# A change to a kernel

A Trainium2 kernel in raw Bass. Each change is traced through the code before it is run; then its result is given, and at the end why.

## The kernel

This version passes the check below. Parts that the changes do not touch are left out, as marked.

~~~python
from collections import namedtuple
from contextlib import ExitStack
import numpy as np
import concourse.bass as bass
from concourse import mybir
F32 = mybir.dt.float32
BF16 = mybir.dt.bfloat16
I32 = mybir.dt.int32
U32 = mybir.dt.uint32
ALU = mybir.AluOpType
ACT = mybir.ActivationFunctionType
AX = mybir.AxisListType
P = 128
B = 8
T = 256
D = 256
C = D // P
TT = T // P
N = B * T
H = 16
# ... lines 21 to 24 left out
EPS = 1e-5
MASKED = -1e30
BANK = 512
W_COLS = 9984
DH16 = D // H
HB = 64
# ... lines 31 to 33 left out
XK = CTX + T
# ... lines 35 to 37 left out
CAP = 320
E3 = 8
LOGITS = 32
# ... lines 41 to 46 left out
def columns(parts):
    at, out = 0, {}
    for name, n in parts:
        out[name] = (at, n)
        at += n
    return out
CONST = columns([("ident", 128), ("causal", 128), ("causal_t", 128), ("block", 128), ("tri", 128), ("ones", 128),
# ... lines 54 to 57 left out
_MHA = [("wq", C * D), ("wk", C * D), ("wv", C * D), ("wo", C * D), ("bq", C), ("bk", C), ("bv", D), ("bo", D),
        ("bk_even", C), ("bk_odd", C)]
SCAN = columns([("wx", C * P), ("wd", C * P), ("wg", C * P), ("bx", 1), ("bd", 1), ("bg", 1), ("a_log", 16),
                ("b", 16), ("c0", 16), ("d", 1)])
SCAN_COLS = sum(n for _, n in SCAN.values())
PACK = [
    columns([("wq", C * D), ("bq", C), ("nat", C * 1024), ("nat_b", 512), ("write1", C * 192), ("write2", C * 192),
             ("read", C * 384), ("wo", C * D), ("bo", D), ("mem_scale", H), ("decay", H), ("kv_gate", 1), ("decay_rows", 3)]),
    columns(_XATT),
# ... lines 67 to 73 stand in the diff
    columns([("wout", 4 * D), ("bo", D), ("scan", 4 * SCAN_COLS)]),
    columns(_MHA),
    columns([("gate", C * LOGITS)]),
]
def part(image, table, name, chunks=None):
    at, n = table[name]
    v = image[:, at:at + n]
    return v.rearrange("p (c n) -> p c n", c=chunks) if chunks else v
def tail_dve(nc, S, dve, meanwhile=None):
    for tt in range(TT):
        nc.vector.bn_stats(S.bst[:, tt, :], S.ysb[:, tt, :])
    dve.drain()
    for tt in range(TT):
        last = nc.vector.bn_aggr(S.mv[:, tt, :], S.bst[:, tt, :])
    last.then_inc(S.ln_stat, 1)
# ... lines 89 to 94 left out
    for tt in range(TT):
        last = nc.vector.tensor_scalar(S.yn[:, tt, :], S.ysb[:, tt, :], S.mv[:, tt, 0:1], S.rstd[:, tt:tt + 1],
                                       ALU.subtract, ALU.mult)
    last.then_inc(S.yn_ready_pe, 1)
    dve.drain().then_inc(S.yn_ready_pool, 1)
def pool_rstd(nc, S, pool):
    pool.wait_ge(S.ln_stat, 1)
    pool.sem_inc(S.ln_stat, -1)
    nc.gpsimd.tensor_scalar(S.rstd[:], S.mv[:, :, 1], EPS, None, ALU.add)
    pool.drain()
    nc.gpsimd.tensor_tensor(S.rstd[:], S.rstd[:], part(S.const, CONST, "neg_half")[:, 0:TT], ALU.pow)\
        .then_inc(S.ln_rstd, 1)
def tail_pool(nc, S, pool, b):
    pool_rstd(nc, S, pool)
    pool.wait_ge(S.yn_ready_pool, 1)
    pool.sem_inc(S.yn_ready_pool, -1)
    nc.gpsimd.tensor_copy(S.x_nat[:, bass.ds(b * TT, TT), :], S.yn[:]).then_inc(S.yn_free, 1)
def tail_pe(nc, S, pe, slot):
    pe.wait_ge(S.yn_ready_pe, 1)
    pe.sem_inc(S.yn_ready_pe, -1)
    for c in range(C):
        for tt in range(TT):
            last = nc.tensor.transpose(S.O[:, slot, (c * TT + tt) * P:(c * TT + tt + 1) * P],
                                       S.yn[:, tt, c * P:(c + 1) * P], S.ident)
    last.then_inc(S.yt_full, 1)
def tail_act(nc, S, act, slot, b):
    act.wait_ge(S.yt_full, 1)
    act.sem_inc(S.yt_full, -1)
    act.sem_inc(S.yn_free, 1)
    nc.scalar.activation(S.x_t[:, :, bass.ds(b * T, T)],
                         S.O[:, slot, :].rearrange("p (c t) -> p c t", c=C), ACT.Copy).then_inc(S.o_free[slot], 1)
def pool_residual(nc, S, pool, b, bias=None):
# ... lines 127 to 132 left out
        for tt in range(TT):
            last = nc.gpsimd.tensor_tensor(S.xres[:, tt, :], S.x_nat[:, bass.ds(b * TT + tt, 1), :].rearrange("p a d -> p (a d)"), bias, ALU.add)
        last.then_inc(S.xres_ready, 1)
def dve_output(nc, S, dve, slot, meanwhile=None):
    dve.wait_ge(S.y_full, 1)
    dve.sem_inc(S.y_full, -1)
    dve.wait_ge(S.xres_ready, 1)
    dve.sem_inc(S.xres_ready, -1)
    nc.vector.tensor_tensor(S.ysb[:], S.O[:, slot, :].rearrange("p (t d) -> p t d", t=TT), S.xres[:], ALU.add)\
        .then_inc(S.o_free[slot], 1)
    dve.drain().then_inc(S.xres_free, 1)
    tail_dve(nc, S, dve, meanwhile)
def sync_x(nc, S, sp, b):
    sp.wait_ge(S.xc_free, 1)
    sp.sem_inc(S.xc_free, -1)
    sp.dma_start(S.xc[:, :, 1:1 + T], S.x_t[:, :, bass.ds(b * T, T)]).then_inc(S.xc_ready, 16)
# ... lines 149 to 158 left out
def keep_warm(nc, S, out, n):
    for _ in range(n):
        nc.tensor.matmul(out, S.ident, S.ctx_t[:, 0, 0:BANK], start=True, stop=True)
def settle(engine, mark, total):
    engine.wait_ge(mark, total)
    engine.sem_inc(mark, -total)
def cross16(nc, S, k, scale):
    W, TB, M = S.arena[k % 2], PACK[k], S.marks
    used = sum(n for _, n in TB.values())
    NK = B * CTX
    with ExitStack() as ctx:
        def sb(name, shape, dt=F32):
            return ctx.enter_context(nc.sbuf_tensor(f"{name}_{k}", shape, dt))
# ... lines 172 to 181 left out
        ysb = sb("ysb_own", [P, 2, TT, D])
        bst = sb("bst_own", [P, 2, TT, 6])
        mv = sb("mv_own", [P, 2, TT, 2])
        rstd = sb("rstd_own", [P, 2, TT])
# ... lines 186 to 210 left out
        def _(pe):
# ... lines 212 to 221 left out
            def keys(t):
# ... lines 223 to 227 left out
            def values(pair):
# ... lines 229 to 302 left out
            def transposed(b):
                pe.wait_ge(M.yn_ready, b + 1)
                y = S_y if b < B - 1 else S_q
                for c in range(C):
                    for tt in range(TT):
                        last = nc.tensor.transpose(y[:, (c * TT + tt) * P:(c * TT + tt + 1) * P],
                                                   S.x_nat[:, b * TT + tt, c * P:(c + 1) * P], S.ident)
                last.then_inc(M.yt_full, 1)
# ... lines 311 to 379 left out
            def transposed(b):
                act.wait_ge(M.yt_full, b + 1)
                y = S_y if b < B - 1 else S_q
                nc.scalar.activation(S.x_t[:, :, b * T:(b + 1) * T], y.rearrange("p (c t) -> p c t", c=C), ACT.Copy)\
                    .then_inc(M.xt_done, 1)
# ... lines 385 to 410 left out
        def _(dve):
# ... lines 412 to 436 left out
            def normalised(b):
                dve.wait_ge(M.rstd_ready, b + 1)
                for tt in range(TT):
                    last = nc.vector.tensor_scalar(S.x_nat[:, b * TT + tt, :], ysb[:, b % 2, tt, :], mv[:, b % 2, tt, 0:1],
                                                   rstd[:, b % 2, tt:tt + 1], ALU.subtract, ALU.mult)
                last.then_inc(M.yn_ready, 1)
# ... lines 443 to 449 left out
            def values(pair):
# ... lines 451 to 498 left out
                nc.gpsimd.tensor_tensor(rstd[:, b % 2, :], rstd[:, b % 2, :], part(S.const, CONST, "neg_half")[:, 0:TT], ALU.pow)\
# ... lines 500 to 503 left out
def causal16(nc, S, k, scale):
    W, TB, M = S.arena[k % 2], PACK[k], S.marks
    used = sum(n for _, n in TB.values())
    with ExitStack() as ctx:
        def sb(name, shape, dt=F32):
            return ctx.enter_context(nc.sbuf_tensor(f"{name}_{k}", shape, dt))
# ... lines 510 to 519 left out
        ysb = sb("ysb_own", [P, 2, TT, D])
        bst = sb("bst_own", [P, 2, TT, 6])
        mv = sb("mv_own", [P, 2, TT, 2])
        rstd = sb("rstd_own", [P, 2, TT])
# ... lines 524 to 534 left out
        def _(sp):
            def keys(b):
# ... lines 537 to 770 left out
            def transposed(b):
                act.wait_ge(M.yt_full, b + 1)
                y = S_y if b < B - 1 else S_q
                nc.scalar.activation(S.x_t[:, :, b * T:(b + 1) * T], y.rearrange("p (c t) -> p c t", c=C), ACT.Copy)\
                    .then_inc(M.xt_done, 1)
# ... lines 776 to 838 left out
            def normalised(b):
                dve.wait_ge(M.rstd_ready, b + 1)
                for tt in range(TT):
                    last = nc.vector.tensor_scalar(S.x_nat[:, b * TT + tt, :], ysb[:, b % 2, tt, :], mv[:, b % 2, tt, 0:1],
                                                   rstd[:, b % 2, tt:tt + 1], ALU.subtract, ALU.mult)
                last.then_inc(M.yn_ready, 1)
# ... lines 845 to 888 left out
                nc.gpsimd.tensor_tensor(rstd[:, b % 2, :], rstd[:, b % 2, :], part(S.const, CONST, "neg_half")[:, 0:TT], ALU.pow)\
# ... lines 890 to 894 left out
    W, TB, M = S.arena[k % 2], PACK[k], S.marks
    used = sum(n for _, n in TB.values())
    with ExitStack() as ctx:
        def sb(name, shape, dt=F32):
            return ctx.enter_context(nc.sbuf_tensor(f"{name}_{k}", shape, dt))
# ... lines 900 to 1118 left out
            def transposed(b):
                act.wait_ge(M.yt_full, b + 1)
                nc.scalar.activation(S.x_t[:, :, b * T:(b + 1) * T], S_y.rearrange("p (c t) -> p c t", c=C), ACT.Copy)\
                    .then_inc(M.xt_done, 1)
# ... lines 1123 to 1182 left out
            def normalised(b):
                dve.wait_ge(M.rstd_ready, b + 1)
                for tt in range(TT):
                    last = nc.vector.tensor_scalar(S.x_nat[:, b * TT + tt, :], S.ysb[:, tt, :], S.mv[:, tt, 0:1],
                                                   S.rstd[:, tt:tt + 1], ALU.subtract, ALU.mult)
                last.then_inc(M.yn_ready, 1)
# ... lines 1189 to 1219 left out
                nc.gpsimd.tensor_tensor(S.rstd[:], S.rstd[:], part(S.const, CONST, "neg_half")[:, 0:TT], ALU.pow)\
# ... lines 1221 to 1225 left out
    W, TB, M = S.arena[k % 2], PACK[k], S.marks
# ... lines 1227 to 1231 left out
        at = [(i, name) for i in range(-AHEAD, B + 4) for name, of in jobs.items() if 0 <= i + of < B]
# ... lines 1233 to 1237 left out
        def sb(name, shape, dt=F32):
            return ctx.enter_context(nc.sbuf_tensor(f"{name}_{k}", shape, dt))
# ... lines 1240 to 1255 left out
        gate = scratch(TT * H).rearrange("p (t h) -> p t h", t=TT)
# ... lines 1257 to 1268 left out
        ysb = sb("ysb_own", [P, 2, TT, D])
        bst = sb("bst_own", [P, 2, TT, 6])
        mv = sb("mv_own", [P, 2, TT, 2])
        rstd = sb("rstd_own", [P, 2, TT])
# ... lines 1273 to 1610 left out
            def transposed(b):
                mixed_full()
                y = S_y if b < B - 1 else S_q
                nc.scalar.activation(S.x_t[:, :, b * T:(b + 1) * T], y.rearrange("p (c t) -> p c t", c=C), ACT.Copy)\
                    .then_inc(M.yb_done, 1)
# ... lines 1616 to 1726 left out
            def normalised(b):
                dve.wait_ge(M.rstd_ready, b + 1)
                for tt in range(TT):
                    last = nc.vector.tensor_scalar(S.x_nat[:, b * TT + tt, :], ysb[:, b % 2, tt, :], mv[:, b % 2, tt, 0:1],
                                                   rstd[:, b % 2, tt:tt + 1], ALU.subtract, ALU.mult)
                last.then_inc(M.yn_ready, 1)
# ... lines 1733 to 1746 left out
            nc.vector.tensor_tensor(weigh[:], part(S.const, CONST, "sel").rearrange("p (j h) -> p j h", j=RT),
                                    lam[:].unsqueeze(1).to_broadcast([P, RT, H]), ALU.mult)
# ... lines 1749 to 1810 left out
                    nc.gpsimd.tensor_tensor(rstd[:, b % 2, :], rstd[:, b % 2, :], part(S.const, CONST, "neg_half")[:, 0:TT], ALU.pow)\
# ... lines 1812 to 1820 left out
def perceiver(nc, S, k, contexts):
    W, TB, M = S.arena[k % 2], PACK[k], S.marks
# ... lines 1823 to 1840 left out
        at = PERCEIVER_JOBS.index(name)
        return job_at[b, at // 3, at % 3] + 1
    with ExitStack() as ctx:
        def sb(name, shape, dt=F32):
            return ctx.enter_context(nc.sbuf_tensor(f"{name}_{k}", shape, dt))
        q_t = [spare[:, 0:HP * T].rearrange("p (h t) -> p h t", h=HP), sb("q_t", [P, HP, T])[:]]
        at = HP * T
# ... lines 1848 to 1859 left out
        prob = sb("prob", [P, 2, 2, XK])
# ... lines 1861 to 2011 left out
        def _(act):
# ... lines 2013 to 2058 left out
            def spread(m):
                act.wait_ge(M.o_full, m + 1)
                nc.scalar.activation(recb[:, m % 2, :], S_o[:, T:2 * T], ACT.Copy).then_inc(M.recb_sb, 1)
# ... lines 2062 to 2088 left out
        def _(dve):
# ... lines 2090 to 2142 left out
            def normalised(b):
                dve.wait_ge(M.rstd_ready, b + 1)
                for tt in range(TT):
                    last = nc.vector.tensor_scalar(S.x_nat[:, b * TT + tt, :], S.ysb[:, tt, :], S.mv[:, tt, 0:1],
                                                   S.rstd[:, tt:tt + 1], ALU.subtract, ALU.mult)
                last.then_inc(M.yn_ready, 1)
# ... lines 2149 to 2206 left out
        def _(pool):
            neg_half = part(S.const, CONST, "neg_half")
# ... lines 2209 to 2213 left out
            def spread(m):
                pool.wait_ge(M.rec_ready, m + 1)
                nc.gpsimd.tensor_copy(rec_rows[:, m % 2, :, :].rearrange("p q (i d) -> p (q i) d", i=2),
                                      rec[:, m % 2, :, :].rearrange("p q i -> p (q i)").unsqueeze(2).to_broadcast([P, 2 * TT, XD]))\
                    .then_inc(M.rows_ready, 1)
            def rstd(b):
# ... lines 2220 to 2255 left out
        last = nc.tensor.transpose(S.O[:, 0, i * P:(i + 1) * P], logits_t[:, i * P:(i + 1) * P], S.ident)
# ... lines 2257 to 2265 left out
def dve_top(nc, S, dve, gate, prob, top, index, index_f, pick, n, experts):
    NT = B * TT
    for tt in range(NT):
        nc.vector.max(top[:, tt, :], prob[:, tt, :])
    dve.drain()
    for tt in range(NT):
# ... lines 2272 to 2275 left out
    each = [P, NT, experts]
    for j in range(n):
        nc.vector.tensor_tensor(pick[:, :, j, :], part(S.const, CONST, "iota")[:, 0:experts].unsqueeze(1).to_broadcast(each),
                                index_f[:, :, j:j + 1].to_broadcast(each), ALU.is_equal)
# ... lines 2280 to 2287 left out
def moe_silu(nc, S, k):
    W, TB = S.arena[k % 2], PACK[k]
    E, FC, NT = 8, 2, B * TT
    with ExitStack() as ctx:
        def sb(name, shape, dt=F32):
            return ctx.enter_context(nc.sbuf_tensor(f"{name}_{k}", shape, dt))
        prob = sb("prob", [P, NT, E])
        total = sb("total", [P, NT])
        shared_gate = sb("shared_gate", [P, NT])
        top = sb("top", [P, NT, 8])
        index = sb("index", [P, NT, 8], U32)
        index_f = sb("index_f", [P, NT, 8])
        pick = sb("pick", [P, NT, 2, E])
        gate = sb("gate", [P, NT, E])
        gate_b = sb("gate_b", [P, TT, E])
        shared_b = sb("shared_b", [P, TT])
        hid = sb("hid", [P, 2, FC * T])
# ... lines 2305 to 2311 left out
        def _(pe):
# ... lines 2313 to 2316 left out
            def hidden(e, b):
# ... lines 2318 to 2325 left out
            def outputs(src, w, slot):
                pe.wait_ge(S.o_free[slot], 1)
                pe.sem_inc(S.o_free[slot], -1)
                for tt in range(TT):
                    for f in range(FC):
                        last = nc.tensor.matmul(S.O[:, slot, tt * D:(tt + 1) * D], src[:, f * T + tt * P:f * T + (tt + 1) * P],
                                                w[:, f, :], start=(f == 0), stop=(f == FC - 1))
                last.then_inc(S.o_full, 1)
# ... lines 2334 to 2346 left out
            def tail():
                pe.wait_ge(S.o_free[0], 1)
                pe.sem_inc(S.o_free[0], -1)
                tail_pe(nc, S, pe, 0)
# ... lines 2351 to 2368 left out
        def _(act):
# ... lines 2370 to 2377 left out
            def silu(e):
                act.wait_ge(S.h_full, 1)
                act.sem_inc(S.h_full, -1)
                if e < E:
                    act.wait_ge(S.hid_free, 1)
                    act.sem_inc(S.hid_free, -1)
                    nc.scalar.activation(hid[:, e % 2, :], S.R[:, e % 2, 0:FC * T], ACT.Silu).then_inc(S.r_free[e % 2], 1)
                    act.drain().then_inc(S.h_ready, 1)
                else:
                    nc.scalar.activation(sg[:], S.R[:, e % 2, 0:FC * T], ACT.Silu).then_inc(S.r_free[e % 2], 1)
# ... lines 2388 to 2402 left out
        def _(dve):
            each = [P, NT, E]
# ... lines 2405 to 2410 left out
            nc.vector.tensor_tensor(in_fours(prob), logits[:, :, :, 0:E],
                                    total[:].rearrange("p (j i) -> p j i", j=4).unsqueeze(3).to_broadcast([P, 4, 4, E]), ALU.subtract).then_inc(S.o_free[0], 1)
# ... lines 2413 to 2424 left out
            def batch(b):
# ... lines 2426 to 2428 left out
                for e in range(E):
# ... lines 2430 to 2435 left out
                    last.then_inc(S.o_free[(e + 1) % 2], 1)
# ... lines 2437 to 2441 left out
                nc.vector.tensor_tensor(sg[:], sg[:], S.R[:, (E + 1) % 2, 0:FC * T], ALU.mult).then_inc(S.r_free[(E + 1) % 2], 1)
# ... lines 2443 to 2445 left out
                for tt in range(TT):
                    last = nc.vector.scalar_tensor_tensor(S.ysb[:, tt, :], S.O[:, 1, tt * D:(tt + 1) * D], shared_b[:, tt:tt + 1],
                                                          S.ysb[:, tt, :], ALU.mult, ALU.add)
                last.then_inc(S.o_free[1], 1)
                dve.drain()
                tail_dve(nc, S, dve)
            with dve.Fori(0, B) as b:
                batch(b)
        @block.gpsimd
        def _(pool):
# ... lines 2456 to 2464 stand in the diff
        prob = sb("prob", [P, NT, E])
        top = sb("top", [P, NT, 8])
# ... lines 2467 to 2560 stand in the diff
            dve.drain().then_inc(S.max_ready, 1)
            dve.wait_ge(S.p_ready, 1)
            dve.sem_inc(S.p_ready, -1)
            nc.vector.tensor_scalar(prob[:], prob[:], 1.0, None, ALU.add)
# ... lines 2565 to 2602 stand in the diff
        def sb(name, shape, dt=F32):
            return ctx.enter_context(nc.sbuf_tensor(f"{name}_{k}", shape, dt))
        rhs_i = sb("rhs_i", [P, C, D])
        rhs_q = sb("rhs_q", [P, C, D])
        col_scale = sb("col_scale", [P, 2])
        col_inv = sb("col_inv", [P, 2])
        unround = sb("unround", [P, 1])
        row_scale = sb("row_scale", [P, 4, TT])
        row_inv = sb("row_inv", [P, TT])
        rows_i = sb("rows_i", [P, 2, TT, D])
        rows_q = sb("rows_q", [P, 2, C, T])
        ysb = sb("ysb_own", [P, 2, TT, D])
        bst = sb("bst_own", [P, TT, 6])
        mv = sb("mv_own", [P, 2, TT, 2])
        rstd = sb("rstd_own", [P, 2, TT])
# ... lines 2618 to 2622 left out
        def _(pe):
# ... lines 2624 to 2632 left out
            def product(b):
                pe.wait_ge(M.rows_ready, b + 1)
                if b >= 2:
                    pe.wait_ge(M.y_read, b - 1)
# ... lines 2637 to 2640 left out
                last.then_inc(M.y_full, 1)
            def transposed(b):
                pe.wait_ge(M.yn_ready, b + 1)
                if b >= 2:
                    pe.wait_ge(M.xt_done, b - 1)
# ... lines 2646 to 2649 left out
                last.then_inc(M.yt_full, 1)
# ... lines 2651 to 2657 left out
            last.then_inc(M.k_full, 1)
# ... lines 2659 to 2673 left out
        def _(act):
            def rows(b):
                act.wait_ge(M.t_full, b + 1)
                if b >= 2:
                    act.wait_ge(M.y_full, b - 1)
                nc.scalar.activation(rows_q[:, b % 2, :, :].rearrange("p c t -> p (c t)"), S.T[:, b % 2, :], ACT.Identity,
                                     bias=unround[:, 0:1]).then_inc(M.rows_ready, 1)
            def transposed(b):
                act.wait_ge(M.yt_full, b + 1)
                nc.scalar.activation(S.x_t[:, :, b * T:(b + 1) * T], S.R[:, b % 2, 0:BANK].rearrange("p (c t) -> p c t", c=C), ACT.Copy)\
                    .then_inc(M.xt_done, 1)
# ... lines 2685 to 2695 left out
        def _(dve):
# ... lines 2697 to 2705 left out
            def result(b):
                dve.wait_ge(M.y_full, b + 1)
                for tt in range(TT):
                    last = nc.vector.scalar_tensor_tensor(ysb[:, b % 2, tt, :], S.O[:, b % 2, tt * D:(tt + 1) * D], row_scale[:, b % 4, tt:tt + 1],
                                                          S.x_nat[:, b * TT + tt, :], ALU.mult, ALU.add)
                last.then_inc(M.y_read, 1)
# ... lines 2712 to 2718 left out
            def normalised(b):
                dve.wait_ge(M.rstd_ready, b + 1)
                for tt in range(TT):
                    last = nc.vector.tensor_scalar(S.x_nat[:, b * TT + tt, :], ysb[:, b % 2, tt, :], mv[:, b % 2, tt, 0:1],
                                                   rstd[:, b % 2, tt:tt + 1], ALU.subtract, ALU.mult)
                last.then_inc(M.yn_ready, 1)
# ... lines 2725 to 2777 left out
                nc.gpsimd.tensor_tensor(rstd[:, b % 2, :], rstd[:, b % 2, :], part(S.const, CONST, "neg_half")[:, 0:TT], ALU.pow)\
                    .then_inc(M.rstd_ready, 1)
            settle(pool, M.ln_stat, B)
def selective_scan(nc, S, k):
    W, TB, M = S.arena[k % 2], PACK[k], S.marks
    spare = S.arena[(k + 1) % 2]
    used = sum(n for _, n in TB.values())
    CT, NS, DEEP, HELD, PAIR = 4, 16, 6, 10, 2
    UNITS = B // PAIR * CT
    STEPS = UNITS * NS
    with ExitStack() as ctx:
        def sb(name, shape, dt=F32):
            return ctx.enter_context(nc.sbuf_tensor(f"{name}_{k}", shape, dt))
        decay = W[:, used:used + DEEP * BANK].rearrange("p (s n) -> p s n", s=DEEP)
        top = W_COLS - HELD * BANK
# ... lines 2793 to 2805 left out
        ysb = sb("ysb_own", [P, 2, TT, D])
# ... lines 2807 to 2821 left out
        def _(pe):
# ... lines 2823 to 2833 left out
            def gates(i):
# ... lines 2835 to 2845 left out
            def summed(i, n):
# ... lines 2847 to 2850 left out
                for a in range(2):
                    for h in range(2):
                        rows, to = slice(h * HB, (h + 1) * HB), (h + a) % 2 * HB
# ... lines 2854 to 2876 left out
            def transposed(b):
                pe.wait_ge(M.yn_ready, b + 1)
                for c in range(C):
                    for tt in range(TT):
                        last = nc.tensor.transpose(S.O[:, b % PAIR, (c * TT + tt) * P:(c * TT + tt + 1) * P],
                                                   S.x_nat[:, b * TT + tt, c * P:(c + 1) * P], S.ident)
                last.then_inc(M.yt_full, 1)
# ... lines 2884 to 2925 left out
        def _(act):
# ... lines 2927 to 2932 left out
            def gates(i):
# ... lines 2934 to 2949 left out
            def transposed(b):
                act.wait_ge(M.yt_full, b + 1)
                nc.scalar.activation(S.x_t[:, :, b * T:(b + 1) * T], S.O[:, b % PAIR, :].rearrange("p (c t) -> p c t", c=C), ACT.Copy)\
                    .then_inc(M.xt_done, 1)
# ... lines 2954 to 2992 left out
        def _(dve):
# ... lines 2994 to 3020 left out
            def normalised(b):
                dve.wait_ge(M.rstd_ready, b + 1)
                for tt in range(TT):
                    last = nc.vector.tensor_scalar(S.x_nat[:, b * TT + tt, :], ysb[:, b % 2, tt, :], S.mv[:, tt, 0:1],
                                                   S.rstd[:, tt:tt + 1], ALU.subtract, ALU.mult)
                last.then_inc(M.yn_ready, 1)
# ... lines 3027 to 3071 left out
                nc.gpsimd.tensor_tensor(S.rstd[:], S.rstd[:], part(S.const, CONST, "neg_half")[:, 0:TT], ALU.pow)\
                    .then_inc(M.rstd_ready, 1)
            settle(pool, M.ln_stat, B)
def moe_capacity(nc, S, k, out):
    W, TB = S.arena[k % 2], PACK[k]
    FC = F3 // P
    NT = B * TT
# ... lines 3079 to 3083 left out
    with ExitStack() as ctx:
        def sb(name, shape, dt=F32):
            return ctx.enter_context(nc.sbuf_tensor(f"{name}_{k}", shape, dt))
        prob = sb("prob", [P, NT, E3])
        total = sb("total", [P, NT])
        top = sb("top", [P, NT, 8])
        index = sb("index", [P, NT, 8], U32)
        index_f = sb("index_f", [P, NT, 8])
# ... lines 3092 to 3101 left out
        to = sb("to", [P, NT], U32)
        back = sb("back", [P, NT], U32)
        gates = sb("gates", [P, NT])
        bst = sb("bst", [P, NT, 6])
        mv = sb("mv", [P, NT, 2])
        rstd = sb("rstd", [P, NT])
# ... lines 3108 to 3112 left out
        hid = sb("hid", [P, FC, CAP])
# ... lines 3114 to 3151 left out
        def _(pe):
            gate = part(W, TB, "gate", C)
# ... lines 3154 to 3263 left out
        def _(dve):
            iota = part(S.const, CONST, "iota")
# ... lines 3266 to 3269 left out
            nc.vector.tensor_scalar(spare[:], spare[:], part(S.const, CONST, "row"), None, ALU.add)
# ... lines 3271 to 3384 left out
            nc.gpsimd.tensor_tensor(rstd[:], rstd[:], part(S.const, CONST, "neg_half"), ALU.pow).then_inc(S.ln_rstd, 1)
class Shared:
    pass
def decoder(nc, dram, layers=range(12)):
    with ExitStack() as ctx:
        S = Shared()
        def sb(name, shape, dt=F32):
            return ctx.enter_context(nc.sbuf_tensor(name, shape, dt))
        def sem(name):
            return ctx.enter_context(nc.semaphore(name))
        def sems(name, n=2):
            return [sem(f"{name}{i}") for i in range(n)]
        S.max_ready = sem("max_ready")
        S.p_ready = sem("p_ready")
        S.o_full = sem("o_full")
        S.q_full = sem("q_full")
        S.logits_full = sem("logits_full")
        S.logits_sb = sem("logits_sb")
        S.v_full = sem("v_full")
        S.v_full_act = sem("v_full_act")
        S.h_full = sem("h_full")
        S.h_full_up = sem("h_full_up")
        S.y_full = sem("y_full")
        S.at_full = sem("at_full")
        S.yt_full = sem("yt_full")
        S.ln_stat = sem("ln_stat")
        S.ln_rstd = sem("ln_rstd")
        S.yn_ready_pe = sem("yn_ready_pe")
        S.yn_ready_pool = sem("yn_ready_pool")
        S.yn_free = sem("yn_free")
        S.x_ready = sem("x_ready")
        S.xres_ready = sem("xres_ready")
        S.xres_free = sem("xres_free")
        S.xc_ready = sem("xc_ready")
        S.xc_free = sem("xc_free")
        S.setup_act = sem("setup_act")
        S.setup_dve = sem("setup_dve")
        S.hid_free = sem("hid_free")
        S.h_ready = sem("h_ready")
        S.sg_ready = sem("sg_ready")
        S.sh_ready = sem("sh_ready")
        S.zeros_ready = sem("zeros_ready")
        S.slots_clear = sem("slots_clear")
        S.to_ready = sem("to_ready")
        S.scattered = sem("scattered")
        S.dispatched = sem("dispatched")
        S.combined = sem("combined")
        S.gathered = sems("gathered", 4)
        S.ye_free = sem("ye_free")
        S.ye_ready = sem("ye_ready")
        S.out_stored = sem("out_stored")
        S.r_free = sems("r_free")
        S.t_free = sems("t_free")
        S.o_free = sems("o_free")
        S.ew_ready = sems("ew_ready")
        S.ew_free = sems("ew_free")
        S.xe_ready = sems("xe_ready")
        S.xe_free = sems("xe_free")
        S.ye_stored = sems("ye_stored")
        S.weights_ready = sems("weights_ready", len(PACK))
        S.marks = Marks(*[sem(f"a_{name}") for name in Marks._fields])
        loaded = ctx.enter_context(nc.semaphore("loaded"))
        set_up = ctx.enter_context(nc.semaphore("set_up"))
        S.x_nat = sb("x_nat", [P, B * TT, D])
        S.x_pad = sb("x_t", [P, C, N + 1])
        S.x_t = S.x_pad[:, :, 0:N]
        S.ctx_t = sb("ctx_t", [P, C, B * CTX])
# ... lines 3452 to 3465 left out
        S.R = ctx.enter_context(nc.psum_tensor("R", [P, 2, 2 * BANK], F32))
# ... lines 3467 to 3472 left out
        with nc.Block() as block:
            @block.sync
            def _(sp):
# ... lines 3476 to 3483 left out
                sp.sem_inc(S.xc_free, 1)
# ... lines 3485 to 3514 left out
        if layers[-1] != 11:
            with nc.Block() as block:
                @block.sync
                def _(sp):
                    sp.dma_start(dram["out"].rearrange("(t p) d -> p t d", p=P), S.x_nat[:]).then_inc(loaded, 16)
                    sp.wait_ge(loaded, 48)
def pack_inputs(i):
# ... lines 3522 to 3527 left out
    def rep(v):
        v = np.asarray(v).reshape(1, -1)
        return np.broadcast_to(v, (P, v.shape[1]))
# ... lines 3531 to 3542 left out
    def logit_cols(w):
        w = np.asarray(w)
        return mat(np.concatenate([w, np.zeros((D, LOGITS - w.shape[1]), f)], 1))
# ... lines 3546 to 3552 left out
    win, wg = np.asarray(i[s + "W_in"]), np.asarray(i[s + "W_gate"])
    b_in, bg = np.asarray(i[s + "b_in"]), np.asarray(i[s + "b_gate"])
    DI = wg.shape[0]
    col = lambda v: np.asarray(v).reshape(-1, 1)
    scan = []
    for t in range(DI // P):
        r = slice(t * P, (t + 1) * P)
        r2 = slice(DI + t * P, DI + (t + 1) * P)
# ... lines 3561 to 3566 stand in the diff
         mat(cat(lines(w1r, _PI), lines(w1r, _PJ), lines(w2r, _PJ), lines(w2r, _PI))), mat(i[a + "out_w"]), rep(i[a + "out_b"]),
         rep(i[a + "mem_scale"]), rep(i[a + "decay_logits"]), rep(i[a + "kv_gate"]), by_row(i[a + "decay_logits"])],
        xatt("L0_xattn_", "L0_xattn_ln1_w", "L0_xattn_ln1_b", "L0_xattn_ln2_w", "L0_xattn_ln2_b"),
        [experts(i["L0_ffn_w1"]), experts(i["L0_ffn_w2"]), mat(i["L0_ffn_shared_gate_up"]), mat(i["L0_ffn_shared_down"]),
         logit_cols(cat(np.asarray(i["L0_ffn_router_w"]), np.asarray(i["L0_ffn_shared_gate_w"])))],
# ... lines 3572 to 3578 stand in the diff
        [mat(np.asarray(i["L3_attn_W_out"]).T), rep(i["L3_attn_b_out"])] + scan,
        mha(*(np.asarray(i["L3_xattn_" + n]).T for n in ("Wq", "bq", "Wk", "bk", "Wv", "bv", "Wo", "bo"))),
        [logit_cols(i["L3_ffn_gate_w"])],
    ]
    x, c = np.asarray(i["x"]).reshape(N, D), np.asarray(i["ctx_1024"]).reshape(B * CTX, D)
    p, j = np.arange(P)[:, None], np.arange(P)[None, :]
    steps = P + p - np.arange(2 * P)[None, :]
    twice = np.array([1.0 if i == j else 2.0 for i in range(6) for j in range(i, 6)])
    sel = np.kron(np.eye(H), twice[:, None]).reshape(3, 112, H).transpose(1, 0, 2).reshape(112, 3 * H)
    sel = np.concatenate([sel, np.zeros((P - 112, 3 * H))], 0)
    const = cat(np.eye(P), np.where(j <= p, 0, MASKED), np.where(p <= j, 0, MASKED), np.where(p // 64 == j // 64, 0, MASKED),
# ... lines 3590 to 3607 left out
~~~

## The check

Each version is built for the chip and then run in the instruction-level simulator with its race detector on. The run must end, and the outputs must be finite and agree with the reference within bounds. A version can fail by a data race, a semaphore race, a deadlock, NaN or inf, wrong values, a read of memory that it has not written, or a refusal by the build. The simulator fills memory that was never written with NaN and refuses most reads of bytes that still belong to an earlier tile.

## Change 1, to the kernel above

~~~diff
--- before.py
+++ after.py
@@ -67,7 +67,7 @@
     columns([("w1", 8 * C * 256), ("w2", 8 * C * 256), ("gate_up", C * 512), ("down", C * 256), ("router", C * LOGITS)]),
     columns(_MHA),
     columns(_XATT),
-    columns([("keys", C * 1024), ("values", 8 * 256), ("sel", C * LOGITS), ("route_scale", 1)]),
+    columns([("keys", C * 1024), ("values", 8 * 256), ("sel", C * LOGITS), ("route_scale", 1), ("expand", 2 * P)]),
     columns(_MHA),
     columns(_MHA),
     columns([("rhs_t", C * 256)]),
@@ -2456,9 +2456,10 @@
             with pool.Fori(0, B) as b:
                 tail_pool(nc, S, pool, b)
 def moe_relu(nc, S, k):
-    W, TB = S.arena[k % 2], PACK[k]
+    W, TB, M = S.arena[k % 2], PACK[k], S.marks
     E, EH, CHOSEN, NT = 16, 64, 4, B * TT
     HC = E * EH // P
+    G = HC // 2
     with ExitStack() as ctx:
         def sb(name, shape, dt=F32):
             return ctx.enter_context(nc.sbuf_tensor(f"{name}_{k}", shape, dt))
@@ -2467,94 +2468,150 @@
         index = sb("index", [P, NT, 8], U32)
         index_f = sb("index_f", [P, NT, 8])
         pick = sb("pick", [P, NT, CHOSEN, E])
-        gate = sb("gate", [P, NT, E])
+        mask = sb("mask", [P, NT, E])
         total = sb("total", [P, NT])
-        hid = sb("hid", [P, TT, E * EH])
-        hid_t = sb("hid_t", [P, HC, T])
+        gate_wide = sb("gate_wide", [P, NT, 4, 32])
+        gate_t = sb("gate_t", [P, N])
+        hid = sb("hid", [P, 2, HC, T])
+        gates = sb("gates", [P, 2, 2, BANK])
+        ysb = sb("ysb_own", [P, 2, TT, D])
+        bst = sb("bst_own", [P, TT, 6])
+        mv = sb("mv_own", [P, 2, TT, 2])
+        rstd = sb("rstd_own", [P, 2, TT])
         logits_t = sb("logits_t", [P, BANK])
+        banks = [S.T[:, 0, :], S.T[:, 1, :], S.O[:, 0, :], S.O[:, 1, :]]
         block = ctx.enter_context(nc.Block())
+        def hidden_bank(g):
+            return S.R[:, g % 2, g // 2 * BANK:(g // 2 + 1) * BANK]
         @block.sync
         def _(sp):
-            sync_x(nc, S, sp, 0)
             prefetch(nc, S, sp, k + 1)
-            with sp.Fori(1, B) as b:
-                sync_x(nc, S, sp, b)
-            sp.wait_ge(S.xc_free, 1)
         @block.tensor
         def _(pe):
-            keys, values = part(W, TB, "keys", C), part(W, TB, "values", HC)
-            x = S.xc[:, :, 1:1 + T]
+            keys, values, expand = part(W, TB, "keys", C), part(W, TB, "values", HC), part(W, TB, "expand", 2)
+            def hidden(b, g):
+                if b >= 1:
+                    pe.wait_ge(M.exp_done, G * (b - 1) + g + 1)
+                for h in range(2):
+                    for c in range(C):
+                        last = nc.tensor.matmul(hidden_bank(g)[:, h * T:(h + 1) * T], keys[:, c, (2 * g + h) * P:(2 * g + h + 1) * P],
+                                                S.x_t[:, c, b * T:(b + 1) * T], start=(c == 0), stop=(c == C - 1))
+                last.then_inc(M.s_full, 1)
+            def spread(b, half):
+                if b >= 1 or half:
+                    pe.wait_ge(M.kg_ready, 2 * b + half)
+                for r in range(4):
+                    last = nc.tensor.matmul(S.T[:, r // 2, r % 2 * T:(r % 2 + 1) * T], expand[32 * r:32 * r + 32, half, :],
+                                            gate_t[32 * r:32 * r + 32, b * T:(b + 1) * T], start=True, stop=True)
+                last.then_inc(M.st_full, 1)
+            def outputs(b):
+                pe.wait_ge(M.exp_done, G * (b + 1))
+                if b >= 1:
+                    pe.wait_ge(M.y_read, b)
+                for tt in range(TT):
+                    for c in range(HC):
+                        last = nc.tensor.matmul(S.O[:, 0, tt * D:(tt + 1) * D], hid[:, b % 2, c, tt * P:(tt + 1) * P], values[:, c, :],
+                                                start=(c == 0), stop=(c == HC - 1))
+                last.then_inc(M.y_full, 1)
+            def transposed(b):
+                pe.wait_ge(M.yn_ready, b + 1)
+                if b >= 1:
+                    pe.wait_ge(M.xt_done, b)
+                for c in range(C):
+                    for tt in range(TT):
+                        last = nc.tensor.transpose(S.O[:, 1, (c * TT + tt) * P:(c * TT + tt + 1) * P],
+                                                   S.x_nat[:, b * TT + tt, c * P:(c + 1) * P], S.ident)
+                last.then_inc(M.yt_full, 1)
             pe.wait_ge(S.weights_ready[k], 16)
-            def hidden():
-                pe.wait_ge(S.xc_ready, 16)
-                pe.sem_inc(S.xc_ready, -16)
-                for tt in range(TT):
-                    pe.wait_ge(S.r_free[tt], 1)
-                    pe.sem_inc(S.r_free[tt], -1)
-                    for at in (0, BANK):
-                        for c in range(C):
-                            last = nc.tensor.matmul(S.R[:, tt, at:at + BANK], x[:, c, tt * P:(tt + 1) * P], keys[:, c, at:at + BANK],
-                                                    start=(c == 0), stop=(c == C - 1))
-                    last.then_inc(S.h_full, 1)
-            def outputs():
-                for tt in range(TT):
-                    pe.wait_ge(S.h_ready, 1)
-                    pe.sem_inc(S.h_ready, -1)
-                    for j in range(2):
-                        pe.wait_ge(S.t_free[j], 1)
-                        pe.sem_inc(S.t_free[j], -1)
-                        for i in range(4):
-                            last = nc.tensor.transpose(S.T[:, j, i * P:(i + 1) * P], hid[:, tt, (4 * j + i) * P:(4 * j + i + 1) * P], S.ident)
-                        last.then_inc(S.at_full, 1)
-                pe.wait_ge(S.t_free[0], 1)
-                pe.sem_inc(S.t_free[0], -1)
-                pe.wait_ge(S.t_free[1], 1)
-                pe.sem_inc(S.t_free[1], -1)
-                pe.sem_inc(S.t_free[0], 1)
-                pe.sem_inc(S.t_free[1], 1)
-                pe.wait_ge(S.o_free[0], 1)
-                pe.sem_inc(S.o_free[0], -1)
-                for tt in range(TT):
-                    for c in range(HC):
-                        last = nc.tensor.matmul(S.O[:, 0, tt * D:(tt + 1) * D], hid_t[:, c, tt * P:(tt + 1) * P], values[:, c, :],
-                                                start=(c == 0), stop=(c == HC - 1))
-                last.then_inc(S.y_full, 1)
-            def tail():
-                pe.wait_ge(S.o_free[1], 1)
-                pe.sem_inc(S.o_free[1], -1)
-                tail_pe(nc, S, pe, 1)
             pe_logits(nc, S, pe, part(W, TB, "sel", C))
+            hidden(0, 0)
             pe_logits_by_token(nc, S, pe, logits_t)
-            hidden()
-            keep_warm(nc, S, S.T[:, 0, :], 8)
-            outputs()
-            with pe.Fori(0, B - 1):
-                hidden()
-                tail()
-                outputs()
-            keep_warm(nc, S, S.T[:, 0, :], 4)
-            tail()
-            keep_warm(nc, S, S.T[:, 0, :], 2)
+            for g in range(1, G):
+                hidden(0, g)
+            keep_warm(nc, S, S.T[:, 1, :], 20)
+            settle(pe, M.setup, 1)
+            for j, bank in enumerate(banks):
+                for i in range(4):
+                    last = nc.tensor.transpose(bank[:, i * P:(i + 1) * P], gate_wide[:, 4 * j + i, :, :].rearrange("p r e -> p (r e)"), S.ident)
+                last.then_inc(M.k_full, 1)
+            settle(pe, M.k_sb, len(banks))
+            for i in range(B + 2):
+                if i < B:
+                    spread(i, 0)
+                    for g in range(G):
+                        if i >= 1:
+                            hidden(i, g)
+                        if g == 1:
+                            spread(i, 1)
+                if 0 <= i - 1 < B:
+                    if i == B:
+                        keep_warm(nc, S, hidden_bank(0), 2)
+                    outputs(i - 1)
+                if 0 <= i - 2 < B:
+                    if i == B + 1:
+                        keep_warm(nc, S, hidden_bank(0), 7)
+                    transposed(i - 2)
+            keep_warm(nc, S, hidden_bank(0), 2)
+            settle(pe, M.kg_ready, 2 * B)
+            settle(pe, M.exp_done, G * B)
+            settle(pe, M.y_read, B)
+            settle(pe, M.yn_ready, B)
+            settle(pe, M.xt_done, B)
         @block.scalar
         def _(act):
             act_logits(nc, S, act, logits_t)
             act.wait_ge(S.max_ready, 1)
             act.sem_inc(S.max_ready, -1)
             nc.scalar.activation(prob[:], prob[:], ACT.Exp, scale=-1.0).then_inc(S.p_ready, 1)
-            def hidden_transposed():
-                for tt in range(TT):
-                    for j in range(2):
-                        act.wait_ge(S.at_full, 1)
-                        act.sem_inc(S.at_full, -1)
-                        nc.scalar.activation(hid_t[:, 4 * j:4 * j + 4, tt * P:(tt + 1) * P],
-                                             S.T[:, j, :].rearrange("p (c t) -> p c t", c=4), ACT.Copy).then_inc(S.t_free[j], 1)
-            with act.Fori(0, B) as b:
-                hidden_transposed()
-                tail_act(nc, S, act, 1, b)
+            for j, bank in enumerate(banks):
+                act.wait_ge(M.k_full, j + 1)
+                nc.scalar.activation(gate_t[:, j * BANK:(j + 1) * BANK], bank, ACT.Copy).then_inc(M.k_sb, 1)
+            settle(act, M.k_full, len(banks))
+            def spread(b, half):
+                act.wait_ge(M.st_full, 2 * b + half + 1)
+                if b >= 1:
+                    act.wait_ge(M.exp_done, G * (b - 1) + 2 * half + 2)
+                nc.scalar.activation(gates[:, half, :, :], S.T[:], ACT.Copy).then_inc(M.kg_ready, 1)
+            def transposed(b):
+                act.wait_ge(M.yt_full, b + 1)
+                nc.scalar.activation(S.x_t[:, :, b * T:(b + 1) * T], S.O[:, 1, :].rearrange("p (c t) -> p c t", c=C), ACT.Copy)\
+                    .then_inc(M.xt_done, 1)
+            for i in range(B + 2):
+                if i < B:
+                    spread(i, 0)
+                    spread(i, 1)
+                if 0 <= i - 2 < B:
+                    transposed(i - 2)
+            settle(act, M.st_full, 2 * B)
+            settle(act, M.yt_full, B)
         @block.vector
         def _(dve):
+            each = [P, NT, E]
+            four = [P, NT, 4, E]
+            def clipped(b, g):
+                dve.wait_ge(M.s_full, G * b + g + 1)
+                dve.wait_ge(M.kg_ready, 2 * b + g // 2 + 1)
+                nc.vector.scalar_tensor_tensor(hid[:, b % 2, 2 * g:2 * g + 2, :].rearrange("p c t -> p (c t)"), hidden_bank(g), 0.0,
+                                               gates[:, g // 2, g % 2, :], ALU.max, ALU.mult).then_inc(M.exp_done, 1)
+            def result(b):
+                dve.wait_ge(M.y_full, b + 1)
+                nc.vector.tensor_tensor(ysb[:, b % 2, :, :], S.O[:, 0, :].rearrange("p (t d) -> p t d", t=TT),
+                                        S.x_nat[:, b * TT:(b + 1) * TT, :], ALU.add).then_inc(M.y_read, 1)
+                dve.drain()
+                for tt in range(TT):
+                    nc.vector.bn_stats(bst[:, tt, :], ysb[:, b % 2, tt, :])
+                dve.drain()
+                for tt in range(TT):
+                    last = nc.vector.bn_aggr(mv[:, b % 2, tt, :], bst[:, tt, :])
+                last.then_inc(M.ln_stat, 1)
+            def normalised(b):
+                dve.wait_ge(M.rstd_ready, b + 1)
+                for tt in range(TT):
+                    last = nc.vector.tensor_scalar(S.x_nat[:, b * TT + tt, :], ysb[:, b % 2, tt, :], mv[:, b % 2, tt, 0:1],
+                                                   rstd[:, b % 2, tt:tt + 1], ALU.subtract, ALU.mult)
+                last.then_inc(M.yn_ready, 1)
             dve.wait_ge(S.weights_ready[k], 16)
-            each = [P, NT, E]
+            nc.vector.memset(gate_wide[:, :, :, E:32], 0.0)
             dve.wait_ge(S.q_full, 1)
             dve.sem_inc(S.q_full, -1)
             nc.vector.tensor_copy(in_fours(prob), by_token(S, E)).then_inc(S.o_free[0], 1)
@@ -2565,38 +2622,50 @@
             dve.drain()
             nc.vector.reciprocal(prob[:], prob[:])
             dve.drain()
-            dve_top(nc, S, dve, gate, prob, top, index, index_f, pick, CHOSEN, E)
-            nc.vector.tensor_reduce(total[:], gate[:], AX.X, ALU.add)
-            dve.drain()
+            for tt in range(NT):
+                nc.vector.max(top[:, tt, :], prob[:, tt, :])
+            dve.drain()
+            for tt in range(NT):
+                nc.vector.max_index(index[:, tt, :], top[:, tt, :], prob[:, tt, :])
+            nc.vector.tensor_reduce(total[:], top[:, :, 0:CHOSEN], AX.X, ALU.add)
+            dve.drain()
+            nc.vector.tensor_copy(index_f[:], index[:])
             nc.vector.tensor_scalar(total[:], total[:], 1e-9, None, ALU.max)
             dve.drain()
+            nc.vector.tensor_tensor(pick[:], part(S.const, CONST, "iota")[:, 0:E].unsqueeze(1).unsqueeze(1).to_broadcast(four),
+                                    index_f[:, :, 0:CHOSEN].unsqueeze(3).to_broadcast(four), ALU.is_equal)
             nc.vector.reciprocal(total[:], total[:])
             dve.drain()
-            nc.vector.tensor_tensor(gate[:], gate[:], total[:].unsqueeze(2).to_broadcast(each), ALU.mult)
-            dve.drain()
-            nc.vector.tensor_scalar(gate[:], gate[:], part(W, TB, "route_scale"), None, ALU.mult)
-            dve.drain()
-            with dve.Fori(0, B) as b:
-                for tt in range(TT):
-                    dve.wait_ge(S.h_full, 1)
-                    dve.sem_inc(S.h_full, -1)
-                    if tt == TT - 1:
-                        dve.sem_inc(S.xc_free, 1)
-                    nc.vector.scalar_tensor_tensor(hid[:, tt, :].rearrange("p (e h) -> p e h", e=E),
-                                                   S.R[:, tt, :].rearrange("p (e h) -> p e h", e=E), 0.0,
-                                                   gate[:, bass.ds(b * TT + tt, 1), :].rearrange("p a e -> p (a e)").unsqueeze(2).to_broadcast([P, E, EH]),
-                                                   ALU.max, ALU.mult).then_inc(S.r_free[tt], 1)
-                    dve.drain().then_inc(S.h_ready, 1)
-                dve.wait_ge(S.y_full, 1)
-                dve.sem_inc(S.y_full, -1)
-                nc.vector.tensor_tensor(S.ysb[:], S.O[:, 0, :].rearrange("p (t d) -> p t d", t=TT), S.x_nat[:, bass.ds(b * TT, TT), :], ALU.add)\
-                    .then_inc(S.o_free[0], 1)
-                dve.drain()
-                tail_dve(nc, S, dve)
+            nc.vector.tensor_reduce(mask[:], pick[:].rearrange("p t j e -> p t e j"), AX.X, ALU.add)
+            nc.vector.tensor_scalar(total[:], total[:], part(W, TB, "route_scale"), None, ALU.mult)
+            dve.drain()
+            nc.vector.tensor_tensor(prob[:], prob[:], total[:].unsqueeze(2).to_broadcast(each), ALU.mult)
+            dve.drain()
+            nc.vector.tensor_tensor(gate_wide[:, :, :, 0:E], mask[:].unsqueeze(2).to_broadcast(four), prob[:].unsqueeze(2).to_broadcast(four),
+                                    ALU.mult).then_inc(M.setup, 1)
+            for i in range(B + 2):
+                if i < B:
+                    clipped(i, 0)
+                    clipped(i, 1)
+                if 0 <= i - 2 < B:
+                    normalised(i - 2)
+                if i < B:
+                    clipped(i, 2)
+                    clipped(i, 3)
+                if 0 <= i - 1 < B:
+                    result(i - 1)
+            settle(dve, M.s_full, G * B)
+            settle(dve, M.y_full, B)
+            settle(dve, M.rstd_ready, B)
         @block.gpsimd
         def _(pool):
-            with pool.Fori(0, B) as b:
-                tail_pool(nc, S, pool, b)
+            for b in range(B):
+                pool.wait_ge(M.ln_stat, b + 1)
+                nc.gpsimd.tensor_scalar(rstd[:, b % 2, :], mv[:, b % 2, :, 1], EPS, None, ALU.add)
+                pool.drain()
+                nc.gpsimd.tensor_tensor(rstd[:, b % 2, :], rstd[:, b % 2, :], part(S.const, CONST, "neg_half")[:, 0:TT], ALU.pow)\
+                    .then_inc(M.rstd_ready, 1)
+            settle(pool, M.ln_stat, B)
 def int8_product(nc, S, k):
     W, TB, M = S.arena[k % 2], PACK[k], S.marks
     with ExitStack() as ctx:
@@ -3561,6 +3630,8 @@
         scan.append(cat(mat(win[r].T), mat(win[r2].T), mat(wg[r].T), col(b_in[r]), col(b_in[r2]), col(bg[r]),
                         np.asarray(i[s + "A_log"])[r], np.asarray(i[s + "B_mat"])[r], rep(np.asarray(i[s + "C_mat"])[0]),
                         col(np.asarray(i[s + "D_vec"])[r])))
+    row, to = np.arange(P)[:, None], np.arange(2 * P)[None, :]
+    expand = (row % 32 == 2 * (row // 32 + to // P * 4) + to % P // 64) * 1.0
     packs = [
         [mat(qkv[:, :D]), cols(qkv_b[:D]), mat(cat(qkv[:, D:], geo)), rep(qkv_b[D:]),
          mat(cat(lines(w1w, _WI), lines(w1w, _WJ))), mat(cat(lines(w2w, _WJ), lines(w2w, _WI))),
@@ -3572,7 +3643,7 @@
         mha(*(i["L1_attn_" + n] for n in ("Wq", "bq", "Wk", "bk", "Wv", "bv"))),
         xatt("L1_xattn_", "L1_xattn_ln1_g", "L1_xattn_ln1_b", "L1_xattn_ln2_g", "L1_xattn_ln2_b"),
         [mat(np.asarray(i["L1_ffn_keys"]).transpose(1, 0, 2).reshape(D, -1)), mat(np.asarray(i["L1_ffn_values"]).reshape(-1, D)),
-         logit_cols(np.asarray(i["L1_ffn_expert_sel"]).T), rep(i["L1_ffn_route_scale"])],
+         logit_cols(np.asarray(i["L1_ffn_expert_sel"]).T), rep(i["L1_ffn_route_scale"]), expand],
         mha(*(np.asarray(i["L2_attn_" + n]).T for n in ("Wq_w", "Wq_b", "Wk_w", "Wk_b", "Wv_w", "Wv_b", "Wo_w", "Wo_b"))),
         mha(*(i["L2_xattn_" + n] for n in ("Wq", "bq", "Wk", "bk", "Wv", "bv", "Wp", "bp"))),
         [mat(np.asarray(i["L2_ffn_rhs"]).T)],
~~~

### Trace

**Step 1. The diff in order.**
- PACK[5] gains `("expand", 2 * P)`.
- `moe_relu` gains `M` and `G = 4`. SBUF: `mask`, `gate_wide`, `gate_t`, double `hid`, `gates`, own `ysb`/`bst`/`mv`/`rstd`; `gate` and `hid_t` go.
- sync: the `sync_x` calls and the `xc_free` wait go.
- PE: `hidden` into four R banks, `spread` into both T banks, `outputs` into O0, `transposed` into O1, gate transposes into T0, T1, O0, O1.
- ACT: copies to `gate_t`, `gates`, `x_t`.
- DVE: new gate arithmetic, `clipped`, `result`, `normalised`. Pool: `rstd` on M marks.
- `pack_inputs` builds `expand` and appends it.

**Step 2. Pack.** Columns are 2048+2048+64+1+256 = 4417, under 9984. `expand` is [128,256] and sits last in both lists. Its float64 type resembles `np.eye` in `const`; the joining line is left out.

**Step 3. Space.** Local floats are 256+3·128+1024+256+16+2048+2048+4096+2048+1024+12+8+4+512 = 13736, or 54944 bytes. The arenas take 79872, `x_nat` 16384, `x_pad` 16392. `CTX` and the const width are left out, so the total cannot be formed; the known part is 167592 bytes.

**Step 4. Removed handshakes.** The old layer spent and returned `xc_free`, `r_free`, `t_free`, `o_free` and `yn_free` equally: for example, each `sync_x` takes one and DVE gives one at `tt == TT - 1`. Dropping both sides leaves every counter at its entry value. `o_free[0]` is still returned by DVE's logits copy.

**Step 5. Gate arithmetic.** Is anything read before it lands? `top` is drained before `max_index` and the reduce. `index` is drained before the copy to `index_f`, and that copy before `pick`. `pick` is drained before `mask`. `total` passes through max, reciprocal and scale with a drain between each, then `prob *= total`, drain, and the write of `gate_wide[:, :, :, 0:E]`. The sum of the top four equals the former sum of `gate`. The memset fills columns 16 to 31 of each 32, with many drains before `M.setup`, so all 128 columns are written. Shapes [P,16,4,16] agree on all operands.

**Step 6. Transposed gates.** Tile 4j+i of `gate_wide` goes to bank j, columns i·128. Partition 32r+e then holds expert e, and `gate_t` column (4j+i)·128+p is that token. ACT waits `k_full >= j+1`, PE settles `k_sb` at 4. O0 was read by DVE before `setup`. Every bank is thus free before the loop.

**Step 7. Spread values.** For row group r and half h, `expand` is one where row%32 = 2(r+4h)+m//64: chunk c = r+4h, experts 2c and 2c+1. Output r lands in `T[:, r//2, r%2*T]`, so `gates[:, h, r//2, r%2*T:]` holds chunk 4h+r. `clipped` takes `gates[:, g//2, g%2, :]`, chunks 2g and 2g+1, matching `hidden_bank(g)`. For g=3: half 1, slot 1, chunks 6 and 7. Correct. One PSUM operand and one SBUF operand, fp32: legal for DVE.

**Step 8. Do the four spread matmuls collide?** They use row tiles 0, 32, 64, 96, and r=0 and r=1 write disjoint columns of T0 with no wait between. The Trainium skill's PSUM page says different row tiles may not write one bank and quadrant at once and that the chip reports a collision. On silicon this is a real hazard. The stated check is a simulator with a race detector; both writes are in one in-order queue and touch different bytes. Earlier passing code in `summed` also slices contraction rows by `h * HB`, though its output lines are left out. This stays open as the main risk.

**Step 9. T and gates reuse.** spread(0,1) waits `kg_ready >= 1`; spread(3,0) waits 6; spread(7,1) waits 15. Each is exactly the preceding ACT copy. ACT's copy (b,half) waits `exp_done >= 4(b-1)+2half+2`, for (3,1) 12, i.e. clipped(2,3), the last reader of `gates[:,1]`.

**Step 10. R banks.** hidden(3,2) waits `exp_done >= 11`, clipped(2,2). The `keep_warm(nc, S, hidden_bank(0), 2)` at i=8 has no wait of its own: could clipped(7,0) still need R bank 0? PE at i=7 ran transposed(5), waiting `yn_ready >= 6`. DVE at i=7 issues clipped(7,0), clipped(7,1), then normalised(5), on a strict FIFO, and that increment comes from the later instruction. Closed by `pe.wait_ge(M.yn_ready, b + 1)`. The seven at i=9 follow outputs(7), which waited 32.

**Step 11. hid, O, x.** clipped(b) reuses `hid[b%2]`; result(b-2), earlier on DVE, waited `y_full >= b-1`, so outputs(b-2) finished. O0 is guarded by `y_read`, O1 by `xt_done`. PE's x_t reads for b precede `yt_full`. Accumulation groups in a bank run one after another, so a later start clears only the `has_written` bits of finished sums, not their data. `ysb`, `mv`, `rstd` at b%2: normalised(b-2) runs at trip b, result(b) at b+1.

**Step 12. Deadlock.** Trip 0: PE spread(0,0), ACT copies, spread(0,1), DVE clips four. Trip 1: hidden(1,g) needs clips of 0; outputs(0) needs 4; result(0) closes DVE's trip. Trip 2: normalised(0) needs clips (2,0),(2,1), whose matmuls PE issues before its transposed(0). Trips 8 and 9 drain without new inputs. No cycle.

**Step 13. Settling.** PE subtracts 16 from `kg_ready` and 32 from `exp_done` after `yn_ready >= 8`, which implies all clips and all ACT spreads have passed their waits. Other marks have one waiter that settles its own total: `st_full` 16, `s_full` 32, the rest 8. The fields of `Marks` are left out.

**Step 14. hidden(0,0) before the logits transposes.** It writes R bank 0 while ACT may read the bank of `pe_logits`, whose name is left out. Nothing printed shows a clash.

**Step 15. Weighing.** The printed waits cover every reuse, and mapping and counts agree. The riskiest new access is the row-tiled pair into one T bank, covered in the model only by PE queue order, followed by the warm-up write to R bank 0, closed by the `yn_ready` wait. The forecast is that the version passes, with a bank conflict as the leading alternative.

Verdict before the run: it passes the check (chance of passing: 73 in 100).

### Result

The version failed with a data race.

~~~text
PsumBankConflict: PSUM bank conflict (core 0): PE WRITE(T) and the earlier PE WRITE(T) both use PSUM bank 4, partitions 0-31, and nothing orders them: the earlier instruction is PE instruction #8457 and engine PE is only synchronized with PE instructions through #8456. PSUM collision: two Tensor Engine matmuls from different row tiles (stationary operands at SBUF partitions 0 and 32, tiling mode 32x128) write the same PSUM bank quadrant (partitions 0-127 and 0-127) without ordering. The PE array runs different row tiles of one tiling mode concurrently; on trn2 this is NRT error 1004 (PSUM_COLLISION) at 4 or more fp32 columns per matmul and silently wrong sums at 1-2 columns.
Prior Instruction I-17332 :  PE Matmult out=[dt.float32@T_set:[[1024, 128], [1, 256]]] in=[dt.float32@gate_t_5_set:[[2048, 32], [1, 256]], dt.float32@arena1_set+4161:[[9984, 32], [1, 128]]] start_tensor_calc=True stop_tensor_calc=True tile_size=(32, 128) tile_position=(0, 0) 
Current Instruction I-17333 :  PE Matmult out=[dt.float32@T_set+256:[[1024, 128], [1, 256]]] in=[dt.float32@gate_t_5_set+65536:[[2048, 32], [1, 256]], dt.float32@arena1_set+323649:[[9984, 32], [1, 128]]] start_tensor_calc=True stop_tensor_calc=True tile_size=(32, 128) tile_position=(32, 0) 
~~~

## Trying a fix

Step 8 names it: in `spread`, #8457 (r=0, row tile 0) and the next matmul (r=1, row tile 32) write one T bank unordered, as do r=2 and r=3. Each bank needs one row tile per half; `gate_t` repeats the gates in every group, so only `expand` needs regrouping.

~~~diff
--- before.py
+++ after.py
@@ -2502,6 +2502,7 @@
                     pe.wait_ge(M.kg_ready, 2 * b + half)
                 for r in range(4):
-                    last = nc.tensor.matmul(S.T[:, r // 2, r % 2 * T:(r % 2 + 1) * T], expand[32 * r:32 * r + 32, half, :],
-                                            gate_t[32 * r:32 * r + 32, b * T:(b + 1) * T], start=True, stop=True)
+                    at = 32 * (2 * half + r // 2)
+                    last = nc.tensor.matmul(S.T[:, r // 2, r % 2 * T:(r % 2 + 1) * T], expand[at:at + 32, r % 2, :],
+                                            gate_t[at:at + 32, b * T:(b + 1) * T], start=True, stop=True)
                 last.then_inc(M.st_full, 1)
             def outputs(b):
@@ -3632,5 +3633,5 @@
                         col(np.asarray(i[s + "D_vec"])[r])))
     row, to = np.arange(P)[:, None], np.arange(2 * P)[None, :]
-    expand = (row % 32 == 2 * (row // 32 + to // P * 4) + to % P // 64) * 1.0
+    expand = (row % 32 == 2 * (row // 32 * 2 + to // P) + to % P // 64) * 1.0
     packs = [
         [mat(qkv[:, :D]), cols(qkv_b[:D]), mat(cat(qkv[:, D:], geo)), rep(qkv_b[D:]),
~~~

Row group q = 2*half + r//2 and block r%2 give chunk 2q + r%2 = 4*half + r, as `clipped` expects. Within a half each T bank sees one row tile. Between halves and trips the `kg_ready` wait follows the ACT copy of the previous writes. Counts and space are unchanged. The remaining risk is a later fault that this one hid, such as a left-out semaphore order or the end of the layer, so passing is likely. Chance of passing: 85 in 100.

The patched version passed the check.

The run confirms that the regrouped `spread` passes with matching values; the patched version was not run on a chip. It cures the fault: each bank gets one row tile per call. "Each bank needs one row tile per half" is too strong, since a wait between the two matmuls would also serve.

## Why change 1 failed

The deciding rule stands in the message and in the Trainium skill's PSUM page: different row tiles may not write one bank × quadrant at once, and disjoint columns do not help. A chip would be harmed too (this kernel was not run there). In the printed lines of `moe_relu` before the change, `S.T` took only transposes of `hid` and warm-up matmuls, all over 128 partitions, so no two row tiles met in a T bank there.

The trace in hindsight. Step 8 found the exact pair and rightly called it a hazard on silicon and the main risk. Its case for a pass was "both writes are in one in-order queue and touch different bytes." That assumed that the check models only byte overlap and queue order. The skill page it cited excludes both comforts: row tiles of one mode run concurrently, and columns apart in one bank × quadrant still collide. The check itself lists data races.

Its appeal to `summed` gives no support: the printed `to = (h + a) % 2 * HB` gives the two row halves different values of `to` for a given `a`, likely different partition halves, and the output lines are left out. Step 15 repeated the error as "covered in the model only by PE queue order".

Step 13 has a false count: of the marks it calls "the rest 8", `k_full` and `k_sb` total 4 and `setup` 1, each settled correctly. The second doubt, the warm-up write to R bank 0, stays closed by `yn_ready`; the patched version keeps those lines.

To carry over. When matmuls contract over fewer than 128 rows at different start partitions, list row tile against PSUM bank and quadrant for each. Two matmuls from different row tiles of one tiling mode that write one bank × quadrant need a wait that follows the first one's completion, or an explicit drain, between them, whatever their columns and whatever the queue order.
